# A change to a kernel

A Trainium2 kernel in raw Bass. Each change is traced through the code before it is run; then its result is given, and at the end why.

## The inputs

The reference program's inputs, by name, type and shape:

~~~text
L0_attn_x: float32 [16, 512, 128]
L0_attn_Wq: float32 [128, 128]
L0_attn_bq: float32 [128]
L0_attn_Wk: float32 [128, 128]
L0_attn_bk: float32 [128]
L0_attn_Wv: float32 [128, 128]
L0_attn_bv: float32 [128]
L0_attn_Wo: float32 [128, 128]
L0_attn_bo: float32 [128]
L0_attn_relative_k: float32 [255, 8]
L0_attn_relative_v: float32 [255, 8]
L0_ffn_router_w: float32 [128, 8]
L0_ffn_router_b: float32 [8]
L0_ffn_w1: float32 [8, 128, 256]
L0_ffn_b1: float32 [8, 256]
L0_ffn_w2: float32 [8, 256, 128]
L0_ffn_b2: float32 [8, 128]
L0_ffn_sw1: float32 [2, 128, 256]
L0_ffn_sb1: float32 [2, 256]
L0_ffn_sw2: float32 [2, 256, 128]
L0_ffn_sb2: float32 [2, 128]
~~~

## The kernel

This version passes the check below. Parts that the changes do not touch are left out, as marked.

~~~python
import math
from contextlib import ExitStack
import numpy as np
import concourse.bass as bass
from concourse import mybir
F32 = mybir.dt.float32
F16 = mybir.dt.float16
U32 = mybir.dt.uint32
U8 = mybir.dt.uint8
ALU = mybir.AluOpType
ACT = mybir.ActivationFunctionType
AX_X = mybir.AxisListType.X
P = 128
B, L, D = 16, 512, 128
H, DK = 16, 8
MAX_LEN = 128
NE, NS, HID = 8, 2, 256
EXPERTS = NS + NE
LN_EPS = 1e-5
SCALE = float(np.float32(1.0) / np.sqrt(DK).astype(np.float32))
PAIRS = B // 2
TOK = 2 * L
QT = 4
QUADS = 8
ROWS = QT * QUADS
STEPS = L // ROWS
RT = L // P
TILES = STEPS * QUADS
REL_K = 3 * QT * DK
WIN = L + ROWS - QT
RK_COLS = 2 * L - QT
RV_COLS = (L - ROWS) + L
NT = B * L // P
TPB = L // P
S_BANKS = 4
START = 1
LAG = 2
ACT_EVAC = (0, 1, 2, 4, 5, 6)
DVE_EVAC = (3, 7)
M4, M16, IOTA, M8 = 0, 4, 20, 28
IDENT = 36
CONSTS = IDENT + P
def attention_ffn(nc, x, wq_t, wk_t, wv_t, wo_t, bq, bk, bv, bo, rk_win, rv_win, rw, rb, w1, w2, b2,
                  sw1, sw2, sb2, b1_cols, consts, rel_scratch, out):
    with ExitStack() as ctx:
        def sb(name, shape, dt=F32):
            return ctx.enter_context(nc.sbuf_tensor(name, shape, dt))
        def sem(name):
            return ctx.enter_context(nc.semaphore(name))
        ps = ctx.enter_context(nc.psum_tensor("ps", [P, 8, 512], F32))
# ... lines 51 to 59 left out
        wq_s, wk_s, wv_s, wo_s = (sb(n, [P, D]) for n in ("wq_s", "wk_s", "wv_s", "wo_s"))
        bq_col, bk_col, bks_col = (sb(n, [P, 1]) for n in ("bq_col", "bk_col", "bks_col"))
        bq_row, bv_row, bo_row = (sb(n, [P, D]) for n in ("bq_row", "bv_row", "bo_row"))
        rk3 = sb("rk3", [REL_K, RK_COLS])
        rk_split = sb("rk_split", [REL_K, RK_COLS], F16)
        rw_s = sb("rw_s", [P, NE])
        rb_row = sb("rb_row", [P, NE])
        w1_s = sb("w1_s", [P, EXPERTS, HID])
        w2_s = sb("w2_s", [P, EXPERTS, 2, D])
        b1_s = sb("b1_s", [P, EXPERTS, 2])
        b2_s = sb("b2_s", [EXPERTS, D])
        half_pow = sb("half_pow", [P, 8])
        e_const = sb("e_const", [P, TPB])
        settled = sb("settled", [P, 1])
        stats = sb("stats", [P, 8, 6])
        mv = sb("mv", [P, 8, 2])
# ... lines 76 to 94 left out
        probs_t = sb("probs_t", [P, QUADS, RT, P])
# ... lines 96 to 101 left out
        h_t = q_nat[:].rearrange("p b l c -> p b (l c)")
# ... lines 103 to 107 left out
        e_gap = sb("e_gap", [P, TPB])
        prob2 = sb("prob2", [P, TPB, 2])
        pick = sb("pick", [P, TPB, 2, NE])
        comb = sb("comb", [P, 2, TPB, EXPERTS])
        comb_t = sb("comb_t", [EXPERTS, L])
        acc = sb("acc", [P, 2, TPB, D])
        hid = probs[:, 0:4, :].rearrange("p (e k) c -> p e k c", e=2)
        loaded = sem("loaded")
        setup_dve = sem("setup_dve")
        setup_pool = sem("setup_pool")
        x_landed, q_twice_landed, k_both_landed = sem("x_landed"), sem("q_twice_landed"), sem("k_both_landed")
        x_batch_landed = sem("x_batch_landed")
        var_ready, rstd_ready, xn_ready, xn_tr = sem("var_ready"), sem("rstd_ready"), sem("xn_ready"), sem("xn_tr")
        xn_t_ready, proj_done, hi_ready = sem("xn_t_ready"), sem("proj_done"), sem("hi_ready")
        dve_link, ln_link = sem("dve_link"), sem("ln_link")
# ... lines 123 to 128 left out
        av_v_done, av_r_done, v_red, r_red = sem("av_v_done"), sem("av_r_done"), sem("v_red"), sem("r_red")
        step_link = sem("step_link")
        rel_tr, rel_t_ready, rel_stored = sem("rel_tr"), sem("rel_t_ready"), sem("rel_stored")
        rel_landed, rel_nat_tr, o_ready, wo_done = sem("rel_landed"), sem("rel_nat_tr"), sem("o_ready"), sem("wo_done")
        ffn_link, x1_var, x1_rstd = sem("ffn_link"), sem("x1_var"), sem("x1_rstd")
        hn_ready, hn_tr, h_ready = sem("hn_ready"), sem("hn_tr"), sem("h_ready")
        gate_done, gap_ready, e_gap_ready, comb_ready = sem("gate_done"), sem("gap_ready"), sem("e_gap_ready"), sem("comb_ready")
        comb_tr, comb_t_ready, bias_done, acc_ready = sem("comb_tr"), sem("comb_t_ready"), sem("bias_done"), sem("acc_ready")
        up_done, gelu_done, down_done, y_used = sem("up_done"), sem("gelu_done"), sem("down_done"), sem("y_used")
        final_ready, stored = sem("final_ready"), sem("stored")
        LOADS = 24
        SETUP_DVE = 8
        SETUP_POOL = 3
        counted = (ln_link, x_landed, q_twice_landed, k_both_landed, x_batch_landed, av_r_done, av_v_done, bias_done, comb_ready, comb_t_ready, comb_tr, down_done, dve_link,
                   e_gap_ready, evac_act, evac_dve, exp_done, ffn_link, final_ready, gap_ready, gate_done,
                   gelu_done, h_ready, hi_ready, hn_ready, hn_tr, inv_done, max_done, norm_done,
                   o_ready, operands_ready, proj_done, q_rel_ready, q_rel_tr, q_split_ready, r_red, rel_landed,
                   rel_nat_tr, rel_stored, rel_t_ready, rel_tr, rk_landed, rstd_ready, rv_landed, score_done,
                   stat_ready, stat_rel_ready, step_link, stored, tr_done, up_done, v_red, var_ready,
                   wo_done, x1_rstd, x1_var, xn_ready, xn_t_ready, xn_tr, y_used)
        block = ctx.enter_context(nc.Block())
        def bank_h(bank, n):
            return ps[:, bank, :].bitcast(F16)[:, 0:n]
        @block.sync
        def _(sp):
            for semaphore in counted:
                sp.sem_inc(semaphore, START)
            def load(dst, src):
                sp.dma_start(dst, src).then_inc(loaded, 16)
            x_rows = x.rearrange("(n t p) d -> n p t d", t=8, p=P)
            sp.dma_start(x_pair[:], x_rows[0, :, :, :]).then_inc(x_landed, 16)
            load(const[:], consts)
            for dst, src in ((wq_s, wq_t), (wk_s, wk_t), (wv_s, wv_t), (wo_s, wo_t)):
                load(dst[:], src)
            for dst, src in ((bq_col, bq), (bk_col, bk)):
                load(dst[:], src.rearrange("(p a) -> p a", a=1))
            for dst, src in ((bq_row, bq), (bv_row, bv), (bo_row, bo), (rb_row, rb)):
                load(dst[:], src.partition_broadcast(P))
            for piece in range(3):
                load(rk3[piece * 32:piece * 32 + 32, :], rk_win)
            load(rw_s[:], rw)
            load(w1_s[:, 0:NS, :], sw1.rearrange("e d h -> d e h"))
            load(w1_s[:, NS:, :], w1.rearrange("e d h -> d e h"))
            for k in range(2):
                load(w2_s[:, 0:NS, k, :], sw2[:, k * P:(k + 1) * P, :].rearrange("e h d -> h e d"))
                load(w2_s[:, NS:, k, :], w2[:, k * P:(k + 1) * P, :].rearrange("e h d -> h e d"))
            load(b1_s[:], b1_cols)
            load(b2_s[0:NS, :], sb2)
            load(b2_s[NS:, :], b2)
            def value_window(s, multiplied):
                at = sp.snap(sp.to_reg(ROWS * DK * 4 * s))
                blocks = rv_win.bitcast(U8)[:, bass.ds(at, RT * P * DK * 4)].rearrange("p (t c) -> p t c", t=RT)
                sp.wait_ge(av_r_done, START + multiplied)
                sp.dma_start(rv_step[:].bitcast(U8), blocks[:, :, 0:ROWS * DK * 4]).then_inc(rv_landed, 16)
            def double(pair):
                sp.wait_ge(hi_ready, START + pair * 4 + 2)
                for half in range(2):
                    for copy in range(2):
                        sp.dma_start(q_twice[64 * copy:64 * copy + 64, half, :], q_hi[64 * half:64 * half + 64, :]).then_inc(q_twice_landed, 16)
                sp.wait_ge(hi_ready, START + pair * 4 + 4)
                sp.wait_ge(operands_ready, START + pair * 6 + 4)
                for half in range(2):
                    for piece, keys in enumerate((k_hi, k_lo)):
                        sp.dma_start(k_both[64 * piece:64 * piece + 64, half, :], keys[64 * half:64 * half + 64, :]).then_inc(k_both_landed, 16)
            def pair_windows(pair, ahead):
                with sp.Fori(0, STEPS) as s:
# ... lines 195 to 233 left out
            store(B - 1, 1)
            sp.wait_ge(stored, START + 16 * B)
        @block.gpsimd
        def _(pool):
            nc.gpsimd.memset(half_pow[:], -0.5).then_inc(setup_pool, 1)
            nc.gpsimd.memset(e_const[:], math.e).then_inc(setup_pool, 1)
            nc.gpsimd.memset(comb[:], 1.0 / NS).then_inc(setup_pool, 1)
            pool.wait_ge(setup_pool, SETUP_POOL)
            pool.wait_ge(setup_dve, SETUP_DVE)
            def relative_queries(s):
                quads = q_rel[:, bass.ds(s * QUADS, QUADS), :, :].rearrange("k q g h -> k (q g) h")
                nc.gpsimd.tensor_tensor(
                    stat_rel[:].rearrange("k q g l h -> k (q g) l h"),
                    quads.unsqueeze(2).broadcast_to([REL_K, QUADS * 4, QT, DK]),
                    mask4h[0:REL_K].unsqueeze(1).broadcast_to([REL_K, QUADS * 4, QT, DK]), ALU.mult).then_inc(stat_rel_ready, 1)
            def normalise(done, q):
                pool.wait_ge(inv_done, START + done + q + 1)
                nc.gpsimd.tensor_tensor(probs[:, q, :], probs[:, q, :], inv_sum[:, q:q + 1].broadcast_to([P, L]),
                                        ALU.mult).then_inc(norm_done, 1)
            def deviations(pair):
                pool.wait_ge(var_ready, START + pair + 1)
                nc.gpsimd.tensor_tensor(rstd[:], var_eps[:], half_pow[:], ALU.pow).then_inc(rstd_ready, 1)
            def pair_steps(pair, ahead):
                pool.wait_ge(q_rel_ready, START + (pair + 1) * 4)
                relative_queries(0)
                with pool.Fori(0, STEPS - 1) as s:
                    for q in range(QUADS):
                        if q == 6:
                            pool.wait_ge(score_done, START + pair * TILES + (s + 1) * QUADS)
                            relative_queries(s + 1)
                        normalise(pair * TILES + s * QUADS, q)
                for q in range(QUADS):
                    normalise(pair * TILES + (STEPS - 1) * QUADS, q)
                if ahead:
                    deviations(pair + 1)
            deviations(0)
            with pool.Fori(0, PAIRS - 1) as pair:
                pair_steps(pair, True)
            pair_steps(PAIRS - 1, False)
            def prepare(b):
                pool.wait_ge(x1_var, START + b + 1)
                nc.gpsimd.tensor_tensor(rstd[:, 0:TPB], var_eps[:, 0:TPB], half_pow[:, 0:TPB], ALU.pow).then_inc(x1_rstd, 1)
                pool.wait_ge(gap_ready, START + b + 1)
                nc.gpsimd.tensor_tensor(e_gap[:], e_const[:], gap[:], ALU.pow).then_inc(e_gap_ready, 1)
            with pool.Fori(0, B) as b:
                prepare(b)
        @block.scalar
        def _(act):
            act.wait_ge(loaded, 16 * LOADS)
            act.wait_ge(setup_dve, SETUP_DVE)
            def rows_t(pair):
                for half in range(2):
                    act.wait_ge(xn_tr, START + pair * 2 + half + 1)
                    nc.scalar.activation(xn_t[:, half * L:(half + 1) * L], ps[:, half, :], ACT.Copy).then_inc(xn_t_ready, 1)
            def high_halves(pair, n, hi, bias, bank):
                for b in range(2):
                    act.wait_ge(proj_done, START + pair * 8 + n + b + 1)
                    nc.scalar.activation(hi[:, b * L:(b + 1) * L], ps[:, bank + b, :], ACT.Identity,
                                         bias=bias[:, 0:1]).then_inc(hi_ready, 1)
            def relative_queries(pair, b):
                for half in range(2):
                    n = b * 2 + half
                    act.wait_ge(q_rel_tr, START + pair * 4 + n + 1)
                    nc.scalar.activation(q_rel[:, :, n, :], bank_h(n, 8 * P)[0:REL_K, :].rearrange("k (h q) -> k q h", h=DK),
                                         ACT.Copy).then_inc(q_rel_ready, 1)
            def key_window(pair, s):
                act.wait_ge(score_done, START + pair * TILES + s * QUADS)
                act.dma_start(rk_step[:], rk_split[:, bass.ds(L - ROWS - ROWS * s, WIN)]).then_inc(rk_landed, 16)
            def evacuate(pair, s, q):
                act.wait_ge(tr_done, START + pair * TILES + s * QUADS + q + 1)
                nc.scalar.activation(probs_t[:, q, :, :].rearrange("p r c -> p (r c)"), ps[:, 4 + q % 2, :], ACT.Copy).then_inc(evac_act, 1)
            def exponentials(pair, s, q, first):
                act.wait_ge(max_done, START + pair * TILES + s * QUADS + q + 1)
# ... lines 307 to 310 left out
            def rel_out(pair, s):
                act.wait_ge(rel_tr, START + pair * STEPS + s + 1)
                nc.scalar.activation(rel_t[:, bass.ds(s, 1), :, :].rearrange("p s a c -> p (s a c)"), ps[0:32, 6, 256:512],
                                     ACT.Copy).then_inc(rel_t_ready, 1)
            def step(pair, s, first=False, rel=True):
                for q in range(QUADS):
                    if not first and q in ACT_EVAC:
                        evacuate(pair, s - 1, q)
                    if rel and q == 5:
                        rel_out(pair, s - 2)
                    if q:
                        exponentials(pair, s, q - 1, first)
                exponentials(pair, s, QUADS - 1, first)
            def last_step(pair, ahead):
# ... lines 325 to 333 left out
                            high_halves(pair + 1, 0, q_hi, bq_col, 2)
                        if q == 5:
                            high_halves(pair + 1, 2, k_hi, bks_col, 0)
                if ahead:
                    for b in range(2):
                        relative_queries(pair + 1, b)
                rel_out(pair, STEPS - 1)
            def pair_steps(pair, ahead):
                step(pair, 0, first=True, rel=False)
                key_window(pair, 1)
                act.wait_ge(rel_stored, START + pair * 16)
                step(pair, 1, rel=False)
                key_window(pair, 2)
                with act.Fori(2, STEPS - 1) as s:
                    step(pair, s)
                    key_window(pair, s + 1)
                step(pair, STEPS - 1)
                if ahead:
                    key_window(pair + 1, 0)
                last_step(pair, ahead)
# ... lines 354 to 358 left out
                relative_queries(0, b)
            with act.Fori(0, PAIRS - 1) as pair:
                pair_steps(pair, True)
            pair_steps(PAIRS - 1, False)
            def prepare_h(b, slot):
                act.wait_ge(hn_tr, START + b + 1)
                nc.scalar.activation(h_t[:, slot, :], ps[:, 0, :], ACT.Copy).then_inc(h_ready, 1)
            def batch(b, slot, ahead):
                for e in range(EXPERTS):
                    for k in range(2):
                        act.wait_ge(up_done, START + b * 20 + e * 2 + k + 1)
                        act.wait_ge(down_done, START + b * EXPERTS + max(e - 1, 0))
                        nc.scalar.activation(hid[:, e % 2, k, :], ps[:, 4 + k, :], ACT.Gelu, bias=b1_s[:, e, k:k + 1]).then_inc(gelu_done, 1)
                    if ahead and e == 4:
                        prepare_h(b + 1, 1 - slot)
                    if ahead and e == 9:
                        prepare_weights(b + 1)
            def prepare_weights(b):
                act.wait_ge(comb_tr, START + b + 1)
                nc.scalar.activation(comb_t[:], ps[0:EXPERTS, 1, :], ACT.Copy).then_inc(comb_t_ready, 1)
            prepare_h(0, 0)
            prepare_weights(0)
# ... lines 381 to 386 left out
        def _(dve):
            dve.wait_ge(loaded, 16 * LOADS)
            nc.vector.tensor_copy(mask16h[:], const[:, M16:M16 + H]).then_inc(setup_dve, 1)
            nc.vector.tensor_copy(mask8h[:], const[:, M8:M8 + DK]).then_inc(setup_dve, 1)
            nc.vector.tensor_copy(mask4h[:], m4.unsqueeze(2).broadcast_to([P, QT, DK])).then_inc(setup_dve, 1)
            nc.vector.tensor_copy(identh[:], ident).then_inc(setup_dve, 1)
            nc.vector.tensor_copy(rk_split[:], rk3[:]).then_inc(setup_dve, 1)
            nc.vector.tensor_scalar(wk_s[:], wk_s[:], SCALE, None, ALU.mult).then_inc(setup_dve, 1)
            nc.vector.tensor_scalar(bks_col[:], bk_col[:], SCALE, None, ALU.mult).then_inc(setup_dve, 1)
            dve.wait_ge(setup_dve, 7)
            nc.vector.tensor_tensor(rk_split[32:64, :], rk3[32:64, :], rk_split[32:64, :], ALU.subtract).then_inc(setup_dve, 1)
# ... lines 398 to 400 left out
                def __init__(self, semaphore, before):
                    self.semaphore, self.before, self.n = semaphore, before, 0
                def __call__(self, ins):
                    self.n += 1
                    ins.then_inc(self.semaphore, 1)
                def wait(self):
                    dve.wait_ge(self.semaphore, START + self.before + self.n)
                def settle(self):
                    self.wait()
                    nc.vector.memset(settled[:], 0.0)
            LN_LINKS, SPLIT_LINKS = 9, 4
# ... lines 412 to 448 left out
            def values(pair):
                for b in range(2):
                    dve.wait_ge(proj_done, START + pair * 8 + 7 + b)
                    nc.vector.tensor_tensor(v_s[:, b * 4:b * 4 + 4, :], ps[:, b, :].rearrange("p (t c) -> p t c", t=RT),
                                            bv_row[:].unsqueeze(1).broadcast_to([P, RT, D]), ALU.add).then_inc(operands_ready, 1)
# ... lines 454 to 467 left out
            def evacuate(pair, s, q):
                dve.wait_ge(tr_done, START + pair * TILES + s * QUADS + q + 1)
                nc.vector.tensor_copy(probs_t[:, q, :, :].rearrange("p r c -> p (r c)"), ps[:, 4 + q % 2, :]).then_inc(evac_dve, 1)
            def reciprocal(pair, s, q, first):
                dve.wait_ge(exp_done, START + pair * TILES + s * QUADS + q + 1)
                if not first:
                    dve.wait_ge(norm_done, START + pair * TILES + (s - 1) * QUADS + q + 1)
                nc.vector.reciprocal(inv_sum[:, q:q + 1], row_sum[:, q:q + 1]).then_inc(inv_done, 1)
            STEP_LINKS = 2
            def reduce_products(pair, s):
                link = Links(step_link, (pair * STEPS + s) * STEP_LINKS)
                dve.wait_ge(av_v_done, START + pair * STEPS + s + 1)
                link(nc.vector.tensor_tensor(v_masked[:], ps[:, 6, 0:256].rearrange("p (c h) -> p c h", h=4),
                                             m4.unsqueeze(1).broadcast_to([P, 2 * ROWS, 4]), ALU.mult))
                link.wait()
                for b in range(2):
                    last = nc.vector.tensor_reduce(attn_t[:, bass.ds(pair * TOK + b * L + s * ROWS, ROWS)],
                                                   v_masked[:, b * ROWS:(b + 1) * ROWS, :], op=ALU.add, axis=AX_X)
                last.then_inc(v_red, 1)
                dve.wait_ge(av_r_done, START + pair * STEPS + s + 1)
                link(nc.vector.tensor_tensor(r_masked[:], ps[:, 7, 0:256].rearrange("p (g l h) -> p g l h", l=QT, h=DK),
                                             m4.unsqueeze(1).unsqueeze(3).broadcast_to([P, 8, QT, DK]), ALU.mult))
                link.wait()
                nc.vector.tensor_reduce(rel_o[:].rearrange("p a (g h) -> p (a g) h", h=DK), r_masked[:].rearrange("p g l h -> p g h l"),
                                        op=ALU.add, axis=AX_X).then_inc(r_red, 1)
            def step(pair, s, first=False, more=True):
                for q in range(QUADS):
                    if not first and q in DVE_EVAC:
                        evacuate(pair, s - 1, q)
                    dve.wait_ge(score_done, START + pair * TILES + s * QUADS + q + 1)
                    nc.vector.tensor_reduce(neg_max[:, q:q + 1], ps[:, q % S_BANKS, :], op=ALU.max, axis=AX_X,
                                            negate=True).then_inc(max_done, 1)
                    if q >= LAG:
                        reciprocal(pair, s, q - LAG, first)
                for q in range(QUADS - LAG, QUADS):
                    reciprocal(pair, s, q, first)
                if more:
                    queries(pair, s + 1)
            def first_queries(pair):
                dve.wait_ge(q_twice_landed, START + (pair + 1) * 64)
                queries(pair, 0)
            def last_step(pair, ahead):
# ... lines 510 to 516 left out
                if ahead:
                    split_queries(pair + 1)
                    first_queries(pair + 1)
                reduce_products(pair, STEPS - 1)
                if ahead:
                    values(pair + 1)
            def pair_steps(pair, ahead):
                step(pair, 0, first=True)
                with dve.Fori(1, STEPS - 1) as s:
                    step(pair, s)
                    reduce_products(pair, s - 1)
                step(pair, STEPS - 1, more=False)
                if ahead:
                    variances(pair + 1)
                reduce_products(pair, STEPS - 2)
                last_step(pair, ahead)
# ... lines 533 to 542 left out
            FFN_LINKS = 13
            def prepare_attention(b, link):
                dve.wait_ge(rel_nat_tr, START + b + 1)
                nc.vector.tensor_tensor(o_sum_t, ps[:, 0, :], attn_t[:, bass.ds(b * L, L)], ALU.add).then_inc(o_ready, 1)
            def prepare_residual(b, slot, link):
                dve.wait_ge(wo_done, START + b + 1)
                rows = acc[:, slot, :, :]
                dve.wait_ge(x_batch_landed, START + (b + 1) * 16)
                link(nc.vector.tensor_tensor(xn[:, 0:TPB, :], ps[:, 1, :].rearrange("p (t d) -> p t d", t=TPB), x_batch, ALU.add))
                link.wait()
                link(nc.vector.tensor_tensor(rows, xn[:, 0:TPB, :], bo_row[:].unsqueeze(1).broadcast_to([P, TPB, D]), ALU.add))
                link.wait()
                for t in range(TPB):
                    last = nc.vector.bn_stats(stats[:, t, :], acc[:, slot, t, :])
                link(last)
                link.settle()
                for t in range(TPB):
                    last = nc.vector.bn_aggr(mv[:, t, :], stats[:, t, :])
                link(last)
                link.wait()
                nc.vector.tensor_scalar(var_eps[:, 0:TPB], mv[:, 0:TPB, 1], LN_EPS, None, ALU.add).then_inc(x1_var, 1)
            def prepare_norm(b, slot, link):
                dve.wait_ge(x1_rstd, START + b + 1)
                for t in range(TPB):
                    last = nc.vector.tensor_scalar(xn[:, t, :], acc[:, slot, t, :], mv[:, t, 0:1], rstd[:, t:t + 1],
                                                   ALU.subtract, ALU.mult)
                last.then_inc(hn_ready, 1)
            def prepare_gates(b, link):
                dve.wait_ge(gate_done, START + b + 1)
                link(nc.vector.tensor_tensor(gates[:], ps[:, 2, 0:TPB * NE].rearrange("p (t e) -> p t e", t=TPB),
                                             rb_row[:].unsqueeze(1).broadcast_to([P, TPB, NE]), ALU.add))
                link.settle()
                for t in range(TPB):
                    last = nc.vector.max(top8[:, t, :], gates[:, t, :])
                link(last)
                link.settle()
                for t in range(TPB):
                    last = nc.vector.max_index(top_i[:, t, :], top8[:, t, :], gates[:, t, :])
                link(last)
                link.wait()
                link(nc.vector.tensor_copy(top_f[:], top_i[:, :, 0:2]))
                nc.vector.tensor_tensor(gap[:], top8[:, :, 1], top8[:, :, 0], ALU.subtract).then_inc(gap_ready, 1)
            def prepare_comb(b, slot, link):
                dve.wait_ge(e_gap_ready, START + b + 1)
                link(nc.vector.tensor_scalar(prob2[:, :, 1], e_gap[:], 1.0, None, ALU.add))
                link.wait()
                link(nc.vector.reciprocal(prob2[:, :, 0], prob2[:, :, 1]))
                link.wait()
                link(nc.vector.tensor_tensor(prob2[:, :, 1], prob2[:, :, 0], e_gap[:], ALU.mult))
                link.wait()
                for t in range(TPB):
                    for j in range(2):
                        last = nc.vector.tensor_scalar(pick[:, t, j, :], iota8, top_f[:, t, j:j + 1], prob2[:, t, j:j + 1],
                                                       ALU.is_equal, ALU.mult)
                link(last)
                link.wait()
                nc.vector.tensor_tensor(comb[:, slot, :, NS:], pick[:, :, 0, :], pick[:, :, 1, :], ALU.add).then_inc(comb_ready, 1)
            def prepare_bias(b, slot, link):
                dve.wait_ge(bias_done, START + b + 1)
                link(nc.vector.tensor_tensor(acc[:, slot, :, :], ps[:, 3, :].rearrange("p (t d) -> p t d", t=TPB),
                                             acc[:, slot, :, :], ALU.add))
                link.wait()
            def expert(b, slot, e):
                dve.wait_ge(down_done, START + b * EXPERTS + e + 1)
                for t in range(TPB):
                    last = nc.vector.scalar_tensor_tensor(acc[:, slot, t, :], ps[:, 6 + e % 2, t * D:(t + 1) * D],
                                                          comb[:, slot, t, e:e + 1], acc[:, slot, t, :], ALU.mult, ALU.add)
                last.then_inc(final_ready if e == EXPERTS - 1 else y_used, 1)
                if e < EXPERTS - 1:
                    dve.wait_ge(y_used, START + b * (EXPERTS - 1) + e + 1)
                else:
                    dve.wait_ge(final_ready, START + b + 1)
            def batch(b, slot, ahead):
                link = Links(ffn_link, (b + 1) * FFN_LINKS)
                for e in range(EXPERTS):
                    expert(b, slot, e)
                    if ahead:
                        if e == 0:
                            prepare_attention(b + 1, link)
                        if e == 1:
                            dve.wait_ge(stored, START + (b + 1 - 1) * 16)
                            prepare_residual(b + 1, 1 - slot, link)
                        if e == 2:
                            prepare_norm(b + 1, 1 - slot, link)
                        if e == 5:
                            prepare_gates(b + 1, link)
                        if e == 6:
                            prepare_comb(b + 1, 1 - slot, link)
                        if e == 9:
                            prepare_bias(b + 1, 1 - slot, link)
                assert not ahead or link.n == FFN_LINKS, link.n
            link = Links(ffn_link, 0)
            prepare_attention(0, link)
            prepare_residual(0, 0, link)
            prepare_norm(0, 0, link)
            prepare_gates(0, link)
            prepare_comb(0, 0, link)
            prepare_bias(0, 0, link)
            assert link.n == FFN_LINKS, link.n
            with dve.Fori(0, B // 2 - 1) as i:
                batch(2 * i, 0, True)
                batch(2 * i + 1, 1, True)
# ... lines 645 to 647 left out
        def _(pe):
            pe.wait_ge(loaded, 16 * LOADS)
            pe.wait_ge(setup_dve, SETUP_DVE)
            def rows_t(pair):
# ... lines 652 to 656 left out
            def project(w, bank):
                for b in range(2):
                    nc.tensor.matmul(ps[:, bank + b, :], w[:], xn_t[:, b * L:(b + 1) * L], start=True, stop=True).then_inc(proj_done, 1)
            def project_queries(pair):
                pe.wait_ge(xn_t_ready, START + pair * 2 + 2)
                project(wq_s, 2)
            def project_keys(pair):
                project(wk_s, 0)
# ... lines 665 to 671 left out
            def relative_queries(pair, b):
                if b == 0:
                    pe.wait_ge(operands_ready, START + pair * 6 + 4)
                pe.wait_ge(q_split_ready, START + pair * 4 + b * 2 + 2)
                for half in range(2):
                    for h in range(8):
                        pieces = q_split[:, b, half * 8 + h, :, :, :].rearrange("p a l d -> p (a l d)")
                        last = nc.tensor.transpose(bank_h(b * 2 + half, 8 * P)[0:REL_K, h * P:(h + 1) * P], pieces, identh[:])
                    last.then_inc(q_rel_tr, 1)
# ... lines 681 to 750 left out
            def step(pair, s, first=False, rel=True):
                for q in range(QUADS):
                    if not first:
                        transposes(pair, s - 1, q)
                    if rel and q == 4:
                        rel_transposes(pair, s - 2)
                    scores(pair, s, q, first)
                if not first:
                    value_products(pair, s - 1)
                    relative_products(pair, s - 1)
# ... lines 761 to 787 left out
            def pair_steps(pair, ahead):
                step(pair, 0, first=True, rel=False)
                step(pair, 1, rel=False)
                with pe.Fori(2, STEPS) as s:
                    step(pair, s)
                last_step(pair, ahead)
# ... lines 794 to 799 left out
            project_values(0)
            operands(0)
            with pe.Fori(0, PAIRS - 1) as pair:
                pair_steps(pair, True)
            pair_steps(PAIRS - 1, False)
            pe.wait_ge(rel_t_ready, START + PAIRS * STEPS)
            def prepare_attention(b):
                pe.wait_ge(rel_landed, START + (b + 1) * 16 * TPB)
                for t in range(TPB):
                    last = nc.tensor.transpose(ps[:, 0, t * P:(t + 1) * P], rel_nat[:, t, :, :].rearrange("p h d -> p (h d)"), ident)
                last.then_inc(rel_nat_tr, 1)
            def prepare_output(b):
                pe.wait_ge(o_ready, START + b + 1)
                for t in range(TPB):
                    last = nc.tensor.matmul(ps[:, 1, t * D:(t + 1) * D], o_sum_t[:, t * P:(t + 1) * P], wo_s[:], start=True, stop=True)
                last.then_inc(wo_done, 1)
            def prepare_h(b):
                pe.wait_ge(hn_ready, START + b + 1)
                for t in range(TPB):
                    last = nc.tensor.transpose(ps[:, 0, t * P:(t + 1) * P], xn[:, t, :], ident)
                last.then_inc(hn_tr, 1)
            def prepare_gates(b, slot):
                pe.wait_ge(h_ready, START + b + 1)
                for t in range(TPB):
                    last = nc.tensor.matmul(ps[:, 2, t * NE:(t + 1) * NE], h_t[:, slot, t * P:(t + 1) * P], rw_s[:], start=True, stop=True)
                last.then_inc(gate_done, 1)
            def prepare_comb(b, slot):
                pe.wait_ge(comb_ready, START + b + 1)
                for t in range(TPB):
                    last = nc.tensor.transpose(ps[0:EXPERTS, 1, t * P:(t + 1) * P], comb[:, slot, t, :], ident)
                last.then_inc(comb_tr, 1)
            def prepare_bias(b):
                pe.wait_ge(comb_t_ready, START + b + 1)
                for t in range(TPB):
                    last = nc.tensor.matmul(ps[:, 3, t * D:(t + 1) * D], comb_t[:, t * P:(t + 1) * P], b2_s[:], start=True, stop=True)
                last.then_inc(bias_done, 1)
            def up(b, slot, e):
                for k in range(2):
                    pe.wait_ge(gelu_done, START + b * 20 + (e * 2 + k - 1 if e else 0))
                    nc.tensor.matmul(ps[:, 4 + k, :], w1_s[:, e, k * P:(k + 1) * P], h_t[:, slot, :], start=True, stop=True).then_inc(up_done, 1)
            def down(b, e):
                pe.wait_ge(gelu_done, START + b * 20 + e * 2 + 2)
                if e >= 2:
                    pe.wait_ge(y_used, START + b * (EXPERTS - 1) + e - 1)
                else:
                    pe.wait_ge(final_ready, START + b)
                for t in range(TPB):
                    for k in range(2):
                        last = nc.tensor.matmul(ps[:, 6 + e % 2, t * D:(t + 1) * D], hid[:, e % 2, k, t * P:(t + 1) * P], w2_s[:, e, k, :],
                                                start=k == 0, stop=k == 1)
                last.then_inc(down_done, 1)
            def batch(b, slot, ahead):
                up(b, slot, 0)
                for e in range(EXPERTS):
                    if e + 1 < EXPERTS:
                        up(b, slot, e + 1)
                    down(b, e)
                    if ahead:
                        if e == 0:
                            prepare_attention(b + 1)
                        if e == 1:
                            prepare_output(b + 1)
                        if e == 3:
                            prepare_h(b + 1)
                        if e == 4:
                            prepare_gates(b + 1, 1 - slot)
                        if e == 7:
                            prepare_comb(b + 1, 1 - slot)
                        if e == 9:
                            prepare_bias(b + 1)
            prepare_attention(0)
            prepare_output(0)
            prepare_h(0)
            prepare_gates(0, 0)
            prepare_comb(0, 0)
            prepare_bias(0)
            with pe.Fori(0, B // 2 - 1) as i:
                batch(2 * i, 0, True)
                batch(2 * i + 1, 1, True)
            batch(B - 2, 0, True)
            batch(B - 1, 1, False)
def relative_windows(table_k, table_v):
    n = 2 * MAX_LEN - 1
    def at(apart):
        index = apart + MAX_LEN - 1
        return np.clip(np.where(index < 0, index + n, index), 0, n - 1)
    rows, cols = np.arange(QT)[:, None], np.arange(RK_COLS)[None, :]
    keys = table_k[at(cols - (L - QT) - rows)]
    rk = np.ascontiguousarray(keys.transpose(0, 2, 1).reshape(QT * DK, RK_COLS))
    part, cols = np.arange(P)[:, None], np.arange(RV_COLS)[None, :]
# ... lines 890 to 900 left out
def kernel(**inputs):
# ... lines 902 to 919 left out
    for name, a in arrays.items():
        a = np.ascontiguousarray(a)
        in_map["in_" + name] = a
        args.append(nc.dram_tensor("in_" + name, a.shape, mybir.dt.from_np(a.dtype), kind="ExternalInput").ap())
    args.append(nc.dram_tensor("rel_scratch", (B * H, L * DK), F32, kind="Internal").ap())
    args.append(nc.dram_tensor("out", (B * L, D), F32, kind="ExternalOutput").ap())
# ... lines 926 to 929 left out
~~~

## The check

Each version is built for the chip and then run in the instruction-level simulator with its race detector on. The run must end, and the outputs must be finite and agree with the reference within bounds. A version can fail by a data race, a semaphore race, a deadlock, NaN or inf, wrong values, a read of memory that it has not written, or a refusal by the build. The simulator fills memory that was never written with NaN and refuses most reads of bytes that still belong to an earlier tile.

## Change 1, to the kernel above

~~~diff
--- before.py
+++ after.py
@@ -34,6 +34,9 @@
 TPB = L // P
 S_BANKS = 4
 START = 1
+W_SCALE = 64.0
+LOOK = 2
+SLOTS = 4
 LAG = 2
 ACT_EVAC = (0, 1, 2, 4, 5, 6)
 DVE_EVAC = (3, 7)
@@ -66,6 +69,8 @@
         rb_row = sb("rb_row", [P, NE])
         w1_s = sb("w1_s", [P, EXPERTS, HID])
         w2_s = sb("w2_s", [P, EXPERTS, 2, D])
+        w1_h, w1_l = (sb(n, [P, EXPERTS, HID], F16) for n in ("w1_h", "w1_l"))
+        w2_h, w2_l = (sb(n, [P, EXPERTS, 2, D], F16) for n in ("w2_h", "w2_l"))
         b1_s = sb("b1_s", [P, EXPERTS, 2])
         b2_s = sb("b2_s", [EXPERTS, D])
         half_pow = sb("half_pow", [P, 8])
@@ -111,8 +116,12 @@
         comb = sb("comb", [P, 2, TPB, EXPERTS])
         comb_t = sb("comb_t", [EXPERTS, L])
         acc = sb("acc", [P, 2, TPB, D])
+        h_hi, h_lo = (sb(n, [P, 2, L], F16) for n in ("h_hi", "h_lo"))
+        halves = probs_t[:].rearrange("p q r c -> p (q r c)").bitcast(F16).rearrange("p (a s k c) -> p a s k c", a=2, s=SLOTS, k=2)
+        hid_h, hid_l = halves[:, 0], halves[:, 1]
         hid = probs[:, 0:4, :].rearrange("p (e k) c -> p e k c", e=2)
-        loaded = sem("loaded")
+        loaded, ffn_loaded = sem("loaded"), sem("ffn_loaded")
+        w_high, w_low = sem("w_high"), sem("w_low")
         setup_dve = sem("setup_dve")
         setup_pool = sem("setup_pool")
         x_landed, q_twice_landed, k_both_landed = sem("x_landed"), sem("q_twice_landed"), sem("k_both_landed")
@@ -132,20 +141,23 @@
         rel_landed, rel_nat_tr, o_ready, wo_done = sem("rel_landed"), sem("rel_nat_tr"), sem("o_ready"), sem("wo_done")
         ffn_link, x1_var, x1_rstd = sem("ffn_link"), sem("x1_var"), sem("x1_rstd")
         hn_ready, hn_tr, h_ready = sem("hn_ready"), sem("hn_tr"), sem("h_ready")
+        h_low, hid_high, hid_low = sem("h_low"), sem("hid_high"), sem("hid_low")
         gate_done, gap_ready, e_gap_ready, comb_ready = sem("gate_done"), sem("gap_ready"), sem("e_gap_ready"), sem("comb_ready")
         comb_tr, comb_t_ready, bias_done, acc_ready = sem("comb_tr"), sem("comb_t_ready"), sem("bias_done"), sem("acc_ready")
         up_done, gelu_done, down_done, y_used = sem("up_done"), sem("gelu_done"), sem("down_done"), sem("y_used")
         final_ready, stored = sem("final_ready"), sem("stored")
-        LOADS = 24
+        LOADS = 13
+        FFN_LOADS = 11
         SETUP_DVE = 8
         SETUP_POOL = 3
-        counted = (ln_link, x_landed, q_twice_landed, k_both_landed, x_batch_landed, av_r_done, av_v_done, bias_done, comb_ready, comb_t_ready, comb_tr, down_done, dve_link,
+        counted = (h_low, hid_high, ln_link, x_landed, q_twice_landed, k_both_landed, x_batch_landed, av_r_done, av_v_done, bias_done, comb_ready, comb_t_ready, comb_tr, dve_link,
                    e_gap_ready, evac_act, evac_dve, exp_done, ffn_link, final_ready, gap_ready, gate_done,
                    gelu_done, h_ready, hi_ready, hn_ready, hn_tr, inv_done, max_done, norm_done,
                    o_ready, operands_ready, proj_done, q_rel_ready, q_rel_tr, q_split_ready, r_red, rel_landed,
                    rel_nat_tr, rel_stored, rel_t_ready, rel_tr, rk_landed, rstd_ready, rv_landed, score_done,
                    stat_ready, stat_rel_ready, step_link, stored, tr_done, up_done, v_red, var_ready,
                    wo_done, x1_rstd, x1_var, xn_ready, xn_t_ready, xn_tr, y_used)
+        counted_back = (down_done, hid_low)
         block = ctx.enter_context(nc.Block())
         def bank_h(bank, n):
             return ps[:, bank, :].bitcast(F16)[:, 0:n]
@@ -153,28 +165,33 @@
         def _(sp):
             for semaphore in counted:
                 sp.sem_inc(semaphore, START)
+            for semaphore in counted_back:
+                sp.sem_inc(semaphore, SLOTS)
             def load(dst, src):
                 sp.dma_start(dst, src).then_inc(loaded, 16)
+            def load_ffn(dst, src):
+                sp.dma_start(dst, src).then_inc(ffn_loaded, 16)
             x_rows = x.rearrange("(n t p) d -> n p t d", t=8, p=P)
             sp.dma_start(x_pair[:], x_rows[0, :, :, :]).then_inc(x_landed, 16)
             load(const[:], consts)
-            for dst, src in ((wq_s, wq_t), (wk_s, wk_t), (wv_s, wv_t), (wo_s, wo_t)):
+            for piece in range(3):
+                load(rk3[piece * 32:piece * 32 + 32, :], rk_win)
+            for dst, src in ((wq_s, wq_t), (wk_s, wk_t), (wv_s, wv_t)):
                 load(dst[:], src)
             for dst, src in ((bq_col, bq), (bk_col, bk)):
                 load(dst[:], src.rearrange("(p a) -> p a", a=1))
             for dst, src in ((bq_row, bq), (bv_row, bv), (bo_row, bo), (rb_row, rb)):
                 load(dst[:], src.partition_broadcast(P))
-            for piece in range(3):
-                load(rk3[piece * 32:piece * 32 + 32, :], rk_win)
-            load(rw_s[:], rw)
-            load(w1_s[:, 0:NS, :], sw1.rearrange("e d h -> d e h"))
-            load(w1_s[:, NS:, :], w1.rearrange("e d h -> d e h"))
+            load_ffn(wo_s[:], wo_t)
+            load_ffn(rw_s[:], rw)
+            load_ffn(w1_s[:, 0:NS, :], sw1.rearrange("e d h -> d e h"))
+            load_ffn(w1_s[:, NS:, :], w1.rearrange("e d h -> d e h"))
             for k in range(2):
-                load(w2_s[:, 0:NS, k, :], sw2[:, k * P:(k + 1) * P, :].rearrange("e h d -> h e d"))
-                load(w2_s[:, NS:, k, :], w2[:, k * P:(k + 1) * P, :].rearrange("e h d -> h e d"))
-            load(b1_s[:], b1_cols)
-            load(b2_s[0:NS, :], sb2)
-            load(b2_s[NS:, :], b2)
+                load_ffn(w2_s[:, 0:NS, k, :], sw2[:, k * P:(k + 1) * P, :].rearrange("e h d -> h e d"))
+                load_ffn(w2_s[:, NS:, k, :], w2[:, k * P:(k + 1) * P, :].rearrange("e h d -> h e d"))
+            load_ffn(b1_s[:], b1_cols)
+            load_ffn(b2_s[0:NS, :], sb2)
+            load_ffn(b2_s[NS:, :], b2)
             def value_window(s, multiplied):
                 at = sp.snap(sp.to_reg(ROWS * DK * 4 * s))
                 blocks = rv_win.bitcast(U8)[:, bass.ds(at, RT * P * DK * 4)].rearrange("p (t c) -> p t c", t=RT)
@@ -237,7 +254,7 @@
         def _(pool):
             nc.gpsimd.memset(half_pow[:], -0.5).then_inc(setup_pool, 1)
             nc.gpsimd.memset(e_const[:], math.e).then_inc(setup_pool, 1)
-            nc.gpsimd.memset(comb[:], 1.0 / NS).then_inc(setup_pool, 1)
+            nc.gpsimd.memset(comb[:], 1.0 / NS / W_SCALE).then_inc(setup_pool, 1)
             pool.wait_ge(setup_pool, SETUP_POOL)
             pool.wait_ge(setup_dve, SETUP_DVE)
             def relative_queries(s):
@@ -270,13 +287,31 @@
             with pool.Fori(0, PAIRS - 1) as pair:
                 pair_steps(pair, True)
             pair_steps(PAIRS - 1, False)
-            def prepare(b):
+            def deviations_after(b):
                 pool.wait_ge(x1_var, START + b + 1)
                 nc.gpsimd.tensor_tensor(rstd[:, 0:TPB], var_eps[:, 0:TPB], half_pow[:, 0:TPB], ALU.pow).then_inc(x1_rstd, 1)
+            def gate_exponentials(b):
                 pool.wait_ge(gap_ready, START + b + 1)
                 nc.gpsimd.tensor_tensor(e_gap[:], e_const[:], gap[:], ALU.pow).then_inc(e_gap_ready, 1)
-            with pool.Fori(0, B) as b:
-                prepare(b)
+            def low_rows(b, slot, e):
+                pool.wait_ge(hid_high, START + b * EXPERTS + e + 1)
+                n = slot * EXPERTS + e
+                nc.gpsimd.tensor_tensor(hid_l[:, n % SLOTS, :, :], hid[:, n % 2, :, :], hid_h[:, n % SLOTS, :, :],
+                                        ALU.subtract).then_inc(hid_low, 1)
+            def batch(b, slot, ahead):
+                for e in range(EXPERTS):
+                    low_rows(b, slot, e)
+                    if ahead and e == 2:
+                        deviations_after(b + 1)
+                    if ahead and e == 6:
+                        gate_exponentials(b + 1)
+            deviations_after(0)
+            gate_exponentials(0)
+            with pool.Fori(0, B // 2 - 1) as i:
+                batch(2 * i, 0, True)
+                batch(2 * i + 1, 1, True)
+            batch(B - 2, 0, True)
+            batch(B - 1, 1, False)
         @block.scalar
         def _(act):
             act.wait_ge(loaded, 16 * LOADS)
@@ -337,6 +372,10 @@
                 if ahead:
                     for b in range(2):
                         relative_queries(pair + 1, b)
+                else:
+                    act.wait_ge(ffn_loaded, 16 * FFN_LOADS)
+                    nc.scalar.activation(w1_h[:], w1_s[:], ACT.Copy, scale=W_SCALE).then_inc(w_high, 1)
+                    nc.scalar.activation(w2_h[:], w2_s[:], ACT.Copy, scale=W_SCALE).then_inc(w_high, 1)
                 rel_out(pair, STEPS - 1)
             def pair_steps(pair, ahead):
                 step(pair, 0, first=True, rel=False)
@@ -363,12 +402,20 @@
             def prepare_h(b, slot):
                 act.wait_ge(hn_tr, START + b + 1)
                 nc.scalar.activation(h_t[:, slot, :], ps[:, 0, :], ACT.Copy).then_inc(h_ready, 1)
+                nc.scalar.activation(h_hi[:, slot, :], ps[:, 0, :], ACT.Copy).then_inc(h_ready, 1)
+            def hidden(b, slot, e):
+                n = slot * EXPERTS + e
+                act.wait_ge(hid_low, SLOTS + b * EXPERTS + e - 1)
+                for k in range(2):
+                    act.wait_ge(up_done, START + b * 20 + e * 2 + k + 1)
+                    nc.scalar.activation(hid[:, n % 2, k, :], ps[:, 4 + k, :], ACT.Gelu, bias=b1_s[:, e, k:k + 1],
+                                         scale=1.0 / W_SCALE).then_inc(gelu_done, 1)
+                act.wait_ge(down_done, SLOTS + b * EXPERTS + e - SLOTS + 1)
+                act.wait_ge(gelu_done, START + b * 20 + e * 2 + 2)
+                nc.scalar.activation(hid_h[:, n % SLOTS, :, :], hid[:, n % 2, :, :], ACT.Copy).then_inc(hid_high, 1)
             def batch(b, slot, ahead):
                 for e in range(EXPERTS):
-                    for k in range(2):
-                        act.wait_ge(up_done, START + b * 20 + e * 2 + k + 1)
-                        act.wait_ge(down_done, START + b * EXPERTS + max(e - 1, 0))
-                        nc.scalar.activation(hid[:, e % 2, k, :], ps[:, 4 + k, :], ACT.Gelu, bias=b1_s[:, e, k:k + 1]).then_inc(gelu_done, 1)
+                    hidden(b, slot, e)
                     if ahead and e == 4:
                         prepare_h(b + 1, 1 - slot)
                     if ahead and e == 9:
@@ -520,6 +567,12 @@
                 reduce_products(pair, STEPS - 1)
                 if ahead:
                     values(pair + 1)
+                else:
+                    dve.wait_ge(ffn_loaded, 16 * FFN_LOADS)
+                    nc.vector.tensor_scalar(b2_s[:], b2_s[:], W_SCALE, None, ALU.mult).then_inc(w_low, 1)
+                    for n, (weights, high, low) in enumerate(((w1_s, w1_h, w1_l), (w2_s, w2_h, w2_l))):
+                        dve.wait_ge(w_high, n + 1)
+                        nc.vector.scalar_tensor_tensor(low[:], weights[:], W_SCALE, high[:], ALU.mult, ALU.subtract).then_inc(w_low, 1)
             def pair_steps(pair, ahead):
                 step(pair, 0, first=True)
                 with dve.Fori(1, STEPS - 1) as s:
@@ -567,6 +620,9 @@
                     last = nc.vector.tensor_scalar(xn[:, t, :], acc[:, slot, t, :], mv[:, t, 0:1], rstd[:, t:t + 1],
                                                    ALU.subtract, ALU.mult)
                 last.then_inc(hn_ready, 1)
+            def prepare_low(b, slot):
+                dve.wait_ge(h_ready, START + 2 * b + 2)
+                nc.vector.tensor_tensor(h_lo[:, slot, :], ps[:, 0, :], h_hi[:, slot, :], ALU.subtract).then_inc(h_low, 1)
             def prepare_gates(b, link):
                 dve.wait_ge(gate_done, START + b + 1)
                 link(nc.vector.tensor_tensor(gates[:], ps[:, 2, 0:TPB * NE].rearrange("p (t e) -> p t e", t=TPB),
@@ -584,7 +640,7 @@
                 nc.vector.tensor_tensor(gap[:], top8[:, :, 1], top8[:, :, 0], ALU.subtract).then_inc(gap_ready, 1)
             def prepare_comb(b, slot, link):
                 dve.wait_ge(e_gap_ready, START + b + 1)
-                link(nc.vector.tensor_scalar(prob2[:, :, 1], e_gap[:], 1.0, None, ALU.add))
+                link(nc.vector.tensor_scalar(prob2[:, :, 1], e_gap[:], 1.0, W_SCALE, ALU.add, ALU.mult))
                 link.wait()
                 link(nc.vector.reciprocal(prob2[:, :, 0], prob2[:, :, 1]))
                 link.wait()
@@ -603,7 +659,7 @@
                                              acc[:, slot, :, :], ALU.add))
                 link.wait()
             def expert(b, slot, e):
-                dve.wait_ge(down_done, START + b * EXPERTS + e + 1)
+                dve.wait_ge(down_done, SLOTS + b * EXPERTS + e + 1)
                 for t in range(TPB):
                     last = nc.vector.scalar_tensor_tensor(acc[:, slot, t, :], ps[:, 6 + e % 2, t * D:(t + 1) * D],
                                                           comb[:, slot, t, e:e + 1], acc[:, slot, t, :], ALU.mult, ALU.add)
@@ -624,6 +680,8 @@
                             prepare_residual(b + 1, 1 - slot, link)
                         if e == 2:
                             prepare_norm(b + 1, 1 - slot, link)
+                        if e == 4:
+                            prepare_low(b + 1, 1 - slot)
                         if e == 5:
                             prepare_gates(b + 1, link)
                         if e == 6:
@@ -635,6 +693,7 @@
             prepare_attention(0, link)
             prepare_residual(0, 0, link)
             prepare_norm(0, 0, link)
+            prepare_low(0, 0)
             prepare_gates(0, link)
             prepare_comb(0, 0, link)
             prepare_bias(0, 0, link)
@@ -803,6 +862,7 @@
                 pair_steps(pair, True)
             pair_steps(PAIRS - 1, False)
             pe.wait_ge(rel_t_ready, START + PAIRS * STEPS)
+            pe.wait_ge(ffn_loaded, 16 * FFN_LOADS)
             def prepare_attention(b):
                 pe.wait_ge(rel_landed, START + (b + 1) * 16 * TPB)
                 for t in range(TPB):
@@ -819,7 +879,7 @@
                     last = nc.tensor.transpose(ps[:, 0, t * P:(t + 1) * P], xn[:, t, :], ident)
                 last.then_inc(hn_tr, 1)
             def prepare_gates(b, slot):
-                pe.wait_ge(h_ready, START + b + 1)
+                pe.wait_ge(h_ready, START + 2 * b + 1)
                 for t in range(TPB):
                     last = nc.tensor.matmul(ps[:, 2, t * NE:(t + 1) * NE], h_t[:, slot, t * P:(t + 1) * P], rw_s[:], start=True, stop=True)
                 last.then_inc(gate_done, 1)
@@ -834,26 +894,36 @@
                     last = nc.tensor.matmul(ps[:, 3, t * D:(t + 1) * D], comb_t[:, t * P:(t + 1) * P], b2_s[:], start=True, stop=True)
                 last.then_inc(bias_done, 1)
             def up(b, slot, e):
+                if e == 0:
+                    pe.wait_ge(h_low, START + b + 1)
                 for k in range(2):
                     pe.wait_ge(gelu_done, START + b * 20 + (e * 2 + k - 1 if e else 0))
-                    nc.tensor.matmul(ps[:, 4 + k, :], w1_s[:, e, k * P:(k + 1) * P], h_t[:, slot, :], start=True, stop=True).then_inc(up_done, 1)
-            def down(b, e):
-                pe.wait_ge(gelu_done, START + b * 20 + e * 2 + 2)
+                    cols = slice(k * P, (k + 1) * P)
+                    nc.tensor.matmul(ps[:, 4 + k, :], w1_h[:, e, cols], h_hi[:, slot, :], start=True, stop=False)
+                    nc.tensor.matmul(ps[:, 4 + k, :], w1_h[:, e, cols], h_lo[:, slot, :], start=False, stop=False)
+                    nc.tensor.matmul(ps[:, 4 + k, :], w1_l[:, e, cols], h_hi[:, slot, :], start=False, stop=True).then_inc(up_done, 1)
+            def down(b, slot, e):
+                pe.wait_ge(hid_low, SLOTS + b * EXPERTS + e + 1)
                 if e >= 2:
                     pe.wait_ge(y_used, START + b * (EXPERTS - 1) + e - 1)
                 else:
                     pe.wait_ge(final_ready, START + b)
+                place = (slot * EXPERTS + e) % SLOTS
                 for t in range(TPB):
                     for k in range(2):
-                        last = nc.tensor.matmul(ps[:, 6 + e % 2, t * D:(t + 1) * D], hid[:, e % 2, k, t * P:(t + 1) * P], w2_s[:, e, k, :],
-                                                start=k == 0, stop=k == 1)
+                        rows = slice(t * P, (t + 1) * P)
+                        y = ps[:, 6 + e % 2, t * D:(t + 1) * D]
+                        nc.tensor.matmul(y, hid_h[:, place, k, rows], w2_h[:, e, k, :], start=k == 0, stop=False)
+                        nc.tensor.matmul(y, hid_h[:, place, k, rows], w2_l[:, e, k, :], start=False, stop=False)
+                        last = nc.tensor.matmul(y, hid_l[:, place, k, rows], w2_h[:, e, k, :], start=False, stop=k == 1)
                 last.then_inc(down_done, 1)
             def batch(b, slot, ahead):
-                up(b, slot, 0)
                 for e in range(EXPERTS):
-                    if e + 1 < EXPERTS:
-                        up(b, slot, e + 1)
-                    down(b, e)
+                    if e + LOOK < EXPERTS:
+                        up(b, slot, e + LOOK)
+                    elif ahead:
+                        up(b + 1, 1 - slot, e + LOOK - EXPERTS)
+                    down(b, slot, e)
                     if ahead:
                         if e == 0:
                             prepare_attention(b + 1)
@@ -872,7 +942,10 @@
             prepare_h(0)
             prepare_gates(0, 0)
             prepare_comb(0, 0)
+            pe.wait_ge(w_low, 3)
             prepare_bias(0)
+            for e in range(LOOK):
+                up(0, 0, e)
             with pe.Fori(0, B // 2 - 1) as i:
                 batch(2 * i, 0, True)
                 batch(2 * i + 1, 1, True)
~~~

### Trace

1. Hunks in order.
- Constants `W_SCALE = 64`, `LOOK = 2`, `SLOTS = 4`.
- Tiles `w1_h, w1_l, w2_h, w2_l` (F16), `h_hi, h_lo`; `hid_h, hid_l` are views of `probs_t`.
- Semaphores `ffn_loaded, w_high, w_low, h_low, hid_high, hid_low`; `down_done` and `hid_low` start at 4.
- Loads are split 13 / 11; `comb` fill becomes 1/128.
- Pool: `low_rows` per expert, with deviations and gate powers moved inside batches.
- ACT: weight highs, a second `prepare_h` copy, `hidden`.
- DVE: weight lows, `b2_s` scaling, `prepare_low`, scaled `prob2`, new `down_done` base.
- PE: `ffn_loaded` wait, three-matmul `up` and `down`, lookahead of two, a `w_low` wait.

2. Do the load counts match? `loaded`: consts 1, rk3 3, weights 3, columns 2, rows 4, so 13. `ffn_loaded`: wo 1, rw 1, w1 2, w2 4, b1 1, b2 2, so 11. The moved tiles' printed readers are PE (`wo_s`, `rw_s`, `b2_s`), ACT (`b1_s`, weights) and DVE. Each has `wait_ge(ffn_loaded, 16 * FFN_LOADS)` ahead of its first such read.

3. Weight halves: ACT writes both highs and increments `w_high` to 1, then 2. DVE waits 1 and 2, writes lows, and brings `w_low` to 3, `b2_s` included. PE waits `w_low` 3 before `prepare_bias(0)` and the first `up`. ACT raises `w_high` before `rel_out`, so DVE's wait depends on nothing that follows it on DVE.

4. View size: `probs_t` is 8·4·128 = 4096 fp32, or 8192 F16; a·s·k·c = 2·4·2·512 = 8192. First `hid_h` write follows `up_done`, raised by PE after its attention matmuls. The Trainium skill's TensorE page states that matmuls complete in program order, so old reads of `probs_t` and `probs` are over.

5. Slot reuse. n = slot·10+e runs 0 to 19, and 20 is divisible by 4 and 2, so rotation continues across batches. `hid[n % 2]` is overwritten after `hid_low >= 4+10b+e-1`, which is low e-2 finished. At b=0 e=0 that is 3, met by the initial 4; at e=2 it is 5, after low 0. `hid_h` is rewritten after `down_done >= 10b+e+1`: at e=4 that is 5, down 0 finished; at b=1 e=0 it is 11, down 6 of batch 0, whose place is 2, while n=10 also has place 2. Correct. Pool's `hid_l` write follows `hid_high`, which inherits that wait.

6. Does ACT's Copy see its own gelu? `act.wait_ge(gelu_done, START + b * 20 + e * 2 + 2)` stands between them. Pool then reads both after `hid_high`; PE `down` reads `hid_h` and `hid_l` after `hid_low >= 4+10b+e+1`.

7. Could starting two semaphores at 4 create a semaphore race? SP adds before its DMAs; PE and Pool start beyond `loaded` or `setup_dve`, so their increments follow. Early waits of 1 to 4 are met by SP's addition. DVE's `SLOTS + b*EXPERTS + e + 1` is 5 for the first expert, met only by PE's first `down`.

8. Up banks 4 and 5. `up(b,e,k)` waits 2e+k-1 gelus, covering gelu (e-1,k), last reader of that bank. For `up(b+1,0)` the value is 1+20(b+1), all 20 gelus. For `up(b+1,1,0)` it needs gelu (b+1,0,0). Groups are start, middle, stop in order; in `down`, only the first of six matmuls per t starts, and finished columns keep their data because the PSUM page says only bits are cleared.

9. Deadlock around the batch turn? At e=8, PE wants gelus of expert 9: their `up` was issued at e=7, and ACT needs low 7 and, for the Copy of 8, down 4. All are earlier. `h_low` for b+1 comes from DVE at e=4. At e=9, PE wants gelu (b+1,0) before it issues down(b,9). ACT first runs `prepare_weights(b+1)`, whose `comb_tr` PE issued at e=7, then `hidden(b+1,0)`, whose gelus need only low (b,8). Its Copy needs down (b,6). No cycle. The preamble `up(0,0,1)` likewise needs only gelu (0,0,0).

10. Middle of a batch: Pool at e=2 waits `x1_var`, from DVE at e=1 through `wo_done`, issued by PE at e=1. PE at e=3 waits `hn_ready`, from DVE at e=2 after Pool's `x1_rstd`. ACT at e=4 waits `hn_tr`, issued at PE e=3; PE `up(6)` follows. Pool at e=6 waits `gap_ready`, from DVE e=5; PE's e=7 `prepare_comb` follows DVE e=6, needing that Pool power. Closed without down 7.

11. Bank 0 now has a DVE reader. `prepare_low` waits `START + 2*b + 2`, both ACT copies, so ACT and DVE do not read together. The next PE writer is `prepare_attention(b+2)`, after PE's own `h_low` wait in `up(b+1,0)`; for b=0 the preamble `up` holds it. `prepare_gates` writes bank 2 after 2b+1, the first copy, and ACT is strict FIFO. `h_hi`/`h_lo` of the other slot were last read by ups of batch b-1, before `hn_tr` of b+1.

12. Values: W1 scaled by 64 is undone by gelu `scale=1/64`. The shared comb is 1/2/64; `(e+1)*64` reciprocated gives 1/(64(1+e)), times `e_gap` the other. Down is 64·y and `b2_s` is 64·b2, so both cancel. The dropped low·low products are near 2^-22 relative. Routing still uses fp32 `h_t`.

13. Operands: Pool touches SBUF only; DVE `prepare_low` has one PSUM input; F16 matmul pairs match; F16 outputs go to SBUF. `Links` counts stay 13, since `prepare_low` adds none. New SBUF is 20480 + 4096 bytes per partition; the total cannot be formed because declarations are left out. Aliases in left-out declarations (`o_sum_t`, `x_batch`) and ACT's tail are also unseen.

14. No printed line leaves a fault. The riskiest access is the `hid_h` rewrite over the ring, closed by `act.wait_ge(down_done, SLOTS + b * EXPERTS + e - SLOTS + 1)`; next is the bank 0 read, closed by `pe.wait_ge(h_low, START + b + 1)`. The forecast is a pass, with residual risk in unseen space and aliases.

Verdict before the run: it passes the check (chance of passing: 81 in 100).

### Result

The version passed the check.

## Why change 1 passed

A near version failed with a data race:

~~~text
PsumBankConflict: PSUM bank conflict (core 0): DVE READ(ps) and the earlier Activation READ(ps) both use PSUM bank 0, partitions 0-31, and nothing orders them: the earlier instruction is Activation instruction #2132 and engine DVE is only synchronized with Activation instructions through #2131.
Prior Instruction I-1347 : ACT Activation out=[dt.float32@q_nat_set:[[1024, 128], [1, 512]]] in=[dt.float32@ps_set:[[4096, 128], [1, 512]], 0, 1, 0] func=ActivationFunctionType.Copy  update:S[h_ready]++1
[cut]
~~~

From that version to this one:

~~~diff
--- before.py
+++ after.py
@@ -402,6 +402,6 @@
             def prepare_h(b, slot):
                 act.wait_ge(hn_tr, START + b + 1)
+                nc.scalar.activation(h_t[:, slot, :], ps[:, 0, :], ACT.Copy).then_inc(h_ready, 1)
                 nc.scalar.activation(h_hi[:, slot, :], ps[:, 0, :], ACT.Copy).then_inc(h_ready, 1)
-                nc.scalar.activation(h_t[:, slot, :], ps[:, 0, :], ACT.Copy).then_inc(h_ready, 1)
             def hidden(b, slot, e):
                 n = slot * EXPERTS + e
@@ -622,5 +622,5 @@
                 last.then_inc(hn_ready, 1)
             def prepare_low(b, slot):
-                dve.wait_ge(h_ready, START + 2 * b + 1)
+                dve.wait_ge(h_ready, START + 2 * b + 2)
                 nc.vector.tensor_tensor(h_lo[:, slot, :], ps[:, 0, :], h_hi[:, slot, :], ALU.subtract).then_inc(h_low, 1)
             def prepare_gates(b, link):
@@ -880,5 +880,5 @@
                 last.then_inc(hn_tr, 1)
             def prepare_gates(b, slot):
-                pe.wait_ge(h_ready, START + 2 * b + 2)
+                pe.wait_ge(h_ready, START + 2 * b + 1)
                 for t in range(TPB):
                     last = nc.tensor.matmul(ps[:, 2, t * NE:(t + 1) * NE], h_t[:, slot, t * P:(t + 1) * P], rw_s[:], start=True, stop=True)
@@ -941,10 +941,10 @@
             prepare_output(0)
             prepare_h(0)
+            prepare_gates(0, 0)
+            prepare_comb(0, 0)
             pe.wait_ge(w_low, 3)
+            prepare_bias(0)
             for e in range(LOOK):
                 up(0, 0, e)
-            prepare_gates(0, 0)
-            prepare_comb(0, 0)
-            prepare_bias(0)
             with pe.Fori(0, B // 2 - 1) as i:
                 batch(2 * i, 0, True)
~~~

The easiest place to break is PSUM bank 0, which `prepare_h` on ACT now reads twice and `prepare_low` on DVE reads once. The deciding rule is on the PSUM skill page: two engines on one bank and quadrant collide, "reads against reads included". The message applies it: "both use PSUM bank 0, partitions 0-31, and nothing orders them".

In the near version ACT copied `h_hi` first and `h_t` second, and DVE waited for `START + 2 * b + 1`. Its values were ready, since `h_hi` was written, but the `h_t` copy could still be reading bank 0. The message fits: the earlier instruction is #2132, I-1347, whose output is `q_nat_set`, the tensor that `h_t` views, and DVE is synchronized only through #2131, which is likely the `h_hi` copy.

Here `h_t` is copied first and DVE holds at `dve.wait_ge(h_ready, START + 2 * b + 2)`. Each batch adds two increments, so this value means that both copies have finished. The count keeps the readers apart; the copy order alone would not, since the `h_hi` copy reads bank 0 too. The next PE write to bank 0 follows `pe.wait_ge(h_low, START + b + 1)`.

On a chip. No chip run of this version is shown, and a pass in the simulator leaves that open.

The trace in hindsight. The forecast was right. Step 11 decided it: DVE waits for "both ACT copies, so ACT and DVE do not read together". Step 14's quoted `h_low` wait orders the later PE write to that bank, not the two readers. Step 11's opening leaves out that DVE already read bank 0 in `prepare_attention`; what is new is that `prepare_low` reads the same contents as ACT's copies.

Step 9 is false twice. "needs only gelu (0,0,0)": for expert 1, k=0 waits for START+1, but k=1 waits for START+2, gelu (0,0,1) too. Also "whose gelus need only low (b,8)": each also waits on `up_done`; `up(b+1,0)` is issued at e=8, so no cycle follows.

Step 4 rests partly on left-out PE attention lines. The pass settles, for this check, the space and alias doubts of step 13.

To carry over. When a change adds a second engine's read of a PSUM bank, check that its wait counts every earlier engine's access to that bank and quadrant, reads included, and not merely the write that supplies its operand.
